# A change to a kernel

A Trainium2 kernel in raw Bass. Each change is traced through the code before it is run; then its result is given, and at the end why.

## The inputs

The reference program's inputs, by name, type and shape:

~~~text
L0_attn_x: float32 [2, 1024, 128]
L0_attn_Wq: float32 [128, 128]
L0_attn_bq: float32 [128]
L0_attn_Wk: float32 [128, 128]
L0_attn_bk: float32 [128]
L0_attn_Wv: float32 [128, 128]
L0_attn_bv: float32 [128]
L0_attn_Wa: float32 [16, 128]
L0_attn_ba: float32 [16]
L0_attn_Wb: float32 [16, 128]
L0_attn_bb: float32 [16]
L0_attn_conv_q: float32 [128, 1, 4]
L0_attn_conv_k: float32 [128, 1, 4]
L0_attn_conv_v: float32 [128, 1, 4]
L0_attn_Wo: float32 [128, 128]
L0_attn_bo: float32 [128]
L0_ffn_w_gate: float32 [352, 128]
L0_ffn_w_up: float32 [352, 128]
L0_ffn_w_down: float32 [128, 352]
L1_attn_Wqkv: float32 [128, 384]
L1_attn_bqkv: float32 [384]
L1_attn_Wproj: float32 [128, 128]
L1_attn_bproj: float32 [128]
L1_ffn_gate_w: float32 [128, 8]
L1_ffn_sh_gate: float32 [128, 256]
L1_ffn_sh_up: float32 [128, 256]
L1_ffn_sh_down: float32 [256, 128]
L1_ffn_rt_gate: float32 [8, 128, 256]
L1_ffn_rt_up: float32 [8, 128, 256]
L1_ffn_rt_down: float32 [8, 256, 128]
~~~

## The kernel

This version passes the check below. Parts that the changes do not touch are left out, as marked.

~~~python
import concourse.bass as bass
from concourse import mybir
from contextlib import ExitStack
F32 = mybir.dt.float32
BF16 = mybir.dt.bfloat16
I32 = mybir.dt.int32
ALU = mybir.AluOpType
ACT = mybir.ActivationFunctionType
AX = mybir.AxisListType
BATCH, SEQ, D = 2, 1024, 128
TOKENS = BATCH * SEQ
P = 128
# ... lines 13 to 21 left out
EXPERTS = 8
SLOTS = TILES + EXPERTS - 1
def wait(eng, sem, value):
    if not isinstance(value, int) or value > 0:
        eng.wait_ge(sem, value)
class Chain:
    def __init__(self, eng, sem):
        self.eng, self.sem, self.n = eng, sem, 0
    def mark(self, instruction):
        instruction.then_inc(self.sem, 1)
        self.n += 1
        return self.n
    def link(self, instruction):
        self.mark(instruction)
        self.eng.wait_ge(self.sem, self.n)
class Kernel:
    def __init__(self, nc, ctx):
        self.nc, self.ctx, self.stage = nc, ctx, 0
        self.x = self.sb("residual", [P, TILES, D])
        self.stats = self.sb("ln_stats", [P, TILES, 6])
        self.eps = self.sb("ln_eps", [P, 1])
        self.ident = self.sb("ident", [P, P])
        self.stage_sems = None
        self.s_ident = self.sem("s_ident")
# ... lines 46 to 48 left out
    def tile_stats(self, first, count):
        for t in range(first, first + count):
            ins = self.nc.vector.bn_stats(self.stats[:, t, :], self.x[:, t, :])
        return ins
# ... lines 53 to 56 left out
    def sem(self, name):
        if self.stage_sems is None:
            return self.ctx.enter_context(self.nc.semaphore(name))
        self.stage_sems.append(self.nc.alloc_semaphore(name=name))
        return self.stage_sems[-1]
# ... lines 62 to 68 left out
def keep_busy(k, bank, count):
    for _ in range(count):
        k.nc.tensor.matmul(bank, k.ident[:, :], k.ident[:, :].unsqueeze(1).to_broadcast([P, BANK // P, P]), start=True, stop=True)
class Norm:
    def __init__(self, k, tag, ctx, xn=None):
        self.k, self.nc = k, k.nc
        self.stats = k.stats
# ... lines 76 to 80 left out
        self.s_var = k.sem(f"s_var{tag}")
        self.s_std = k.sem(f"s_std{tag}")
        self.s_rstd = k.sem(f"s_rstd{tag}")
        self.s_xn = k.sem(f"s_xn{tag}")
    def on_vector_stats(self, ch):
# ... lines 86 to 91 left out
        nc.vector.scalar_tensor_tensor(tmp[:, 4, :], tmp[:, 3, :], D / 4, tmp[:, 2, :], ALU.mult, ALU.add).then_inc(self.s_var, 1)
# ... lines 93 to 104 left out
class Quant:
# ... lines 106 to 121 left out
    def on_vector(self, ch, src, slot, s_y, halves=False):
# ... lines 123 to 129 left out
        if not halves:
            nc.vector.scalar_tensor_tensor(self.y[:, slot, :], xs, ONE_BELOW, magic, ALU.mult, ALU.add).then_inc(s_y, 1)
            return
        at = [self.half(s) for s in range(2)]
        nc.vector.scalar_tensor_tensor(self.y[:, slot, at[0]], xs[:, at[0]], ONE_BELOW, magic[:, at[0]], ALU.mult, ALU.add).then_inc(s_y, 1)
# ... lines 135 to 144 left out
class Prepare:
    WIDTH = 6 * D + FF
    def __init__(self, k, a, delta, gu, ctx):
# ... lines 148 to 152 left out
        (self.s_x, self.s_w, self.s_dve, self.s_y, self.s_round, self.s_wq, self.s_tp, self.s_ready) = (
            k.sem(n) for n in ("s_x", "s_w", "s_wdve", "s_wy", "s_wround", "s_wq", "s_wtp", "s_wready"))
# ... lines 155 to 164 left out
    def on_gpsimd(self, pool):
        nc, k = self.nc, self.k
        nc.gpsimd.memset(k.ident[:, :], 0.0).then_inc(k.s_ident, 1)
# ... lines 168 to 202 left out
def fp4_ffn(k, tag, a, moe=None, delta=None, causal=None):
# ... lines 204 to 209 left out
    with ExitStack() as ctx:
# ... lines 211 to 218 left out
        gu = k.ps(f"gu{tag}", [P, 2, 2, BANK], ctx=ctx)
# ... lines 220 to 226 left out
        (s_ldve, s_xdve, s_xy, s_xround, s_xq, s_xtp, s_xqT, s_gu, s_silu, s_h, s_hdve, s_hy, s_hround, s_hq, s_tp, s_hqT,
         s_yd, s_res, s_hq1) = (k.sem(f"{n}{tag}") for n in names)
        with nc.Block() as block:
# ... lines 230 to 239 left out
            def _(dve):
# ... lines 241 to 245 left out
                def quantise_h(j):
                    dve.wait_ge(s_silu, j + 1)
                    nc.vector.tensor_tensor(h[:, :, :], silu[:, :, :], gu[:, :, 1, 0:FF], ALU.mult).then_inc(s_h, 1)
                    dve.wait_ge(s_h, j + 1)
# ... lines 250 to 268 left out
                dve.wait_ge(s_res, PAIRS - 2)
                k.tile_stats(0, 2 * (PAIRS - 2))
                dve.wait_ge(s_res, LAST)
                k.tile_stats(2 * (LAST - 1), 2)
                for n, s in enumerate((1, 0)):
                    dve.wait_ge(s_res, PAIRS + n)
# ... lines 275 to 305 left out
            def _(pe):
# ... lines 307 to 313 left out
                def gate_up(j):
                    pe.wait_ge(s_xqT, j // 2 + 1)
                    wait(pe, s_h, j)
# ... lines 317 to 331 left out
                def residual(j):
                    wait(pe, s_res, j - 1)
# ... lines 334 to 353 left out
                def project_last(s):
                    pe.wait_ge(s_res, LAST - s)
                    nc.tensor.matmul(y[:, s, 0:D], k.ident[:, :], k.x[:, 2 * LAST + s, :], start=True, stop=False, skip_group_check=True)
                    pe.wait_ge(s_hqT, PAIRS + 1 - s)
                    for t, (o, n) in enumerate(KT):
                        ins = nc.tensor.matmul(y[:, s, 0:D], hqT[0:n, s, t, :], k.down_wT[0:n, t, :], start=False, stop=(t == len(KT) - 1),
                                               skip_group_check=True)
# ... lines 361 to 373 left out
                for j in range(PAIRS):
                    if j + 2 < PAIRS:
                        gate_up(j + 2)
                    else:
                        pe.wait_ge(s_h, PAIRS)
# ... lines 379 to 392 left out
            def _(act):
                def columns(g):
                    act.wait_ge(s_xtp, g + 1)
                    nc.scalar.copy(xqT[:, g * XTILES * P:(g + 1) * XTILES * P], tp[:, g % 2, :]).then_inc(s_xqT, 1)
                def gate(j):
                    act.wait_ge(s_gu, j + 1)
                    wait(act, s_h, j)
                    nc.scalar.activation(silu[:, :, :], gu[:, :, 0, 0:FF], ACT.Silu).then_inc(s_silu, 1)
                def residual(j):
                    act.wait_ge(s_yd, j + 1)
                    nc.scalar.copy(k.x[:, 2 * j:2 * j + 2, :].rearrange("p t c -> p (t c)"), y[:, j % 2, 0:2 * D]).then_inc(s_res, 1)
                def hidden_columns(j):
# ... lines 405 to 407 left out
                    nc.scalar.copy(hqT[0:KT[2][1], :, 2, :], tp[0:KT[2][1], :, 2 * P:3 * P]).then_inc(s_hqT, 1)
# ... lines 409 to 428 left out
                for n, s in enumerate((1, 0)):
                    act.wait_ge(s_tp, PAIRS + n)
                    nc.scalar.copy(hqT[:, s, 0:2, :].rearrange("p s c -> p (s c)"), tp[:, s, 0:2 * P])
                    nc.scalar.copy(hqT[0:KT[2][1], s, 2, :], tp[0:KT[2][1], s, 2 * P:3 * P]).then_inc(s_hqT, 1)
                for n, s in enumerate((1, 0)):
                    act.wait_ge(s_yd, PAIRS + n)
                    nc.scalar.copy(k.x[:, 2 * LAST + s, :], y[:, s, 0:D]).then_inc(s_res, 1)
# ... lines 436 to 443 left out
class Delta:
    def __init__(self, k, ctx):
# ... lines 446 to 459 left out
        self.s_mask, self.s_maskv, self.s_w = k.sem("s_mask"), k.sem("s_maskv"), k.sem("s_dw")
# ... lines 461 to 483 left out
    def on_vector(self, dve):
        nc, k = self.nc, self.k
        dve.wait_ge(k.s_ident, 2)
        nc.vector.tensor_reduce(self.channel[:, :], k.ident[:, :].rearrange("p (h e) -> p e h", e=DH), AX.X,
                                ALU.add).then_inc(self.s_maskv, 1)
# ... lines 489 to 524 left out
def delta_front(k, delta, kT, decay, nab, bv, qpad, qdiag, xnT):
# ... lines 526 to 528 left out
    GROUP = BANK // P
# ... lines 530 to 535 left out
    with ExitStack() as ctx:
# ... lines 537 to 552 left out
        (s_ldve, s_tp, s_xT, s_pad, s_sel, s_g, s_diag, s_pj, s_used, s_dve, s_cvk, s_key, s_sqk, s_cvv, s_cvlast, s_value, s_ss, s_rt,
         s_inv, s_back, s_fin) = (k.sem(n) for n in (
             "s_dldve", "s_dtp", "s_dxT", "s_dpad", "s_sel", "s_dg", "s_diag", "s_dpj", "s_used", "s_ddve", "s_cvk", "s_dkey",
             "s_sqk", "s_cvv", "s_cvlast", "s_value", "s_ss", "s_rt", "s_inv", "s_back", "s_dfin"))
        with nc.Block() as block:
# ... lines 558 to 569 left out
            def _(pe):
# ... lines 571 to 600 left out
                def key_factors(c):
# ... lines 602 to 606 left out
                    ins.then_inc(s_back, 1)
# ... lines 608 to 633 left out
            def _(act):
                def columns(g):
                    act.wait_ge(s_tp, g + 1)
                    nc.scalar.copy(xnT[:, g * BANK:(g + 1) * BANK], tp[:, g % 2, :]).then_inc(s_xT, 1)
# ... lines 638 to 657 left out
                for j in range(TAPS):
                    nc.scalar.activation(diag[:, j, :], k.ident[:, :], ACT.Identity, scale=delta.taps[:, V, j:j + 1]).then_inc(s_diag, 1)
# ... lines 660 to 686 left out
            def _(dve):
# ... lines 688 to 721 left out
                def scale_keys(c):
                    dve.wait_ge(s_back, c + 1)
# ... lines 724 to 741 left out
def delta_scan(k, delta, hist, qT, kT, decay, nab, bv, s1, qpad, qdiag, xnT):
# ... lines 743 to 749 left out
    with ExitStack() as ctx:
# ... lines 751 to 759 left out
        s_made, s_taken, s_square, s_qsum, s_qroot, s_qn = (
            k.sem(n) for n in ("s_query_made", "s_query_taken", "s_square", "s_qsum", "s_qroot", "s_qn"))
# ... lines 762 to 766 left out
        s_init, s_key, s_kk, s_cross, s_ga, s_aa, s_ub = (
            k.sem(n) for n in ("s_init", "s_key", "s_kk", "s_cross", "s_ga", "s_aa", "s_ub"))
        s_prod, s_sum, s_u, s_y, s_w, s_o1, s_o2, s_dec, s_added, s_state, s_kept = (
            [k.sem(f"{n}{kind}") for kind in range(2)]
# ... lines 771 to 781 left out
        with nc.Block() as block:
            @block.gpsimd
            def _(pool):
# ... lines 785 to 790 left out
                def add_first(kind, p):
                    pool.wait_ge(s_dec[kind], p + 1)
                    pool.wait_ge(s_o1[kind], p + 1)
                    nc.gpsimd.tensor_tensor(decayed[:, kind], decayed[:, kind], outer1[:, kind], ALU.add).then_inc(s_added[kind], 1)
                nc.gpsimd.memset(start[:, OWN], 0.0).then_inc(s_init, 1)
                nc.gpsimd.tensor_copy(start[:, THROUGH], delta.channel[:, :].unsqueeze(2).to_broadcast([P, DH, NC])).then_inc(s_init, 1)
                def join_own(p):
                    pool.wait_ge(s_added[OWN], p + 1)
                    pool.wait_ge(s_o2[OWN], p + 1)
                    nc.gpsimd.tensor_tensor(hist[:, OWN, p], decayed[:, OWN], outer2_own[:, :, :], ALU.add).then_inc(s_state[OWN], 1)
# ... lines 801 to 814 left out
            def _(act):
                nc.scalar.copy(ga[:, :, 1, :], by_pair(decay[:, :, :])[:, :, 1, :]).then_inc(s_ga, 1)
                for p in range(PAIRS):
                    for kind in (THROUGH, OWN):
                        act.wait_ge(s_w[kind], p + 1)
                        nc.scalar.copy(s1[:, kind, p, :], sums[:, kind, 2 if kind == OWN else 1, 0, :]).then_inc(s_kept[kind], 1)
# ... lines 821 to 840 left out
            def _(pe):
# ... lines 842 to 847 left out
                def add_rows(kind, p):
                    pe.wait_ge(s_prod[kind], p + 1)
                    wait(pe, s_kept[kind], p)
                    for e in range(DH):
                        ins = nc.tensor.matmul(sums[:, kind, 0], k.ident[:, :], prod[:, kind, e // HALF, :, e % HALF, :],
# ... lines 853 to 892 left out
                for p in range(PAIRS):
# ... lines 894 to 902 left out
                    elif p + 1 < PAIRS:
                        for _ in range(3):
                            nc.tensor.matmul(query[:, P:], k.ident[:, :], k.ident[:, :].unsqueeze(1).to_broadcast([P, BANK // P - 1, P]),
                                             start=True, stop=True)
                        query_sums(12, TILES).then_inc(s_qsum, 1)
                    else:
                        pe.wait_ge(s_o2[THROUGH], PAIRS - 1)
                        pe.wait_ge(s_o2[OWN], PAIRS - 1)
                        keep_busy(k, keys[:, 0, 0].rearrange("p t e n -> p (t e n)"), 5)
            @block.vector
            def _(dve):
# ... lines 914 to 919 left out
                def weights(kind, p):
# ... lines 921 to 925 left out
                    if kind == OWN:
                        u = sums[:, kind, 2]
                        nc.vector.tensor_tensor(u, sums[:, kind, 1], bv[:, two, :], ALU.add).then_inc(s_ub, 1)
# ... lines 929 to 932 left out
                    nc.vector.tensor_tensor(wt[:, kind, 2, :], u[:, 1, :], wt[:, kind, 0, :], ALU.add).then_inc(s_w[kind], 1)
# ... lines 934 to 941 left out
                def join_through(p):
                    dve.wait_ge(s_o2[THROUGH], p + 1)
                    dve.wait_ge(s_added[THROUGH], p + 1)
                    nc.vector.tensor_tensor(hist[:, THROUGH, p], decayed[:, THROUGH], outer2[:, THROUGH], ALU.add).then_inc(s_state[THROUGH], 1)
# ... lines 946 to 967 left out
                nc.vector.tensor_scalar(delta.q_norm[:, 1, :], delta.q_norm[:, 0, :], NORM_EPS, None, ALU.add).then_inc(s_qn, 1)
                dve.wait_ge(s_qn, 1)
                nc.vector.reciprocal(delta.q_scale[:, :], delta.q_norm[:, 1, :])
def delta_starts(k, delta, hist, first, qT, qa, decay, s1, qw, z, zT, za, zw, spare):
# ... lines 972 to 977 left out
    with ExitStack() as ctx:
# ... lines 979 to 982 left out
        S = k.sb("S", [P, 2, BATCH, P], ctx=ctx)
        psR = k.ps("psR", [P, 2, BANK // P, P], ctx=ctx)
        psS = k.ps("psS", [P, 2, BANK // P, P], ctx=ctx)
        s_qa = k.sem("s_qa")
        s_ends, s_fin, s_chain, s_R, s_T, s_S, s_z, s_cleared, s_early = (
            k.sem(n) for n in ("s_ends", "s_fin2", "s_chain", "s_R", "s_T", "s_S", "s_z", "s_first_cleared", "s_early"))
        by_chunk = hist[:, :, LAST].rearrange("p k e (b n) -> p k b n e", b=BATCH)
        with nc.Block() as block:
# ... lines 991 to 1008 left out
            def _(pe):
                def turned_own(c, b):
                    nc.tensor.transpose(psR[:, c % 2, b, :], fin[:, c % RING, 0, b, :], k.ident[:, :])
                def add_through(c, b):
                    return nc.tensor.matmul(psR[:, c % 2, b, :], fin[:, c % RING, 1, b, :], R[:, c % 2, b, :],
                                            start=False, stop=True, skip_group_check=True)
# ... lines 1015 to 1020 left out
                keep_busy(k, psS[:, 0].rearrange("p n c -> p (n c)"), 2)
                for c in range(CHUNKS):
# ... lines 1023 to 1032 left out
                    for b in range(BATCH):
                        ins = nc.tensor.transpose(psS[:, c % 2, b, :], R[:, c % 2, b, :], k.ident[:, :])
# ... lines 1035 to 1059 left out
            def _(act):
                def spread(c):
                    if c >= RING:
                        act.wait_ge(s_chain, c - RING + 1)
                    if c >= DIRECT:
                        act.wait_ge(s_ends, 2)
                        nc.scalar.copy(fin[:, c % RING].rearrange("p k b (h e) -> p (k b) h e", e=DH),
                                       ends[:, c].rearrange("p k b e -> p (k b) e").unsqueeze(2).to_broadcast([P, 2 * BATCH, HEADS, DH])
                                       ).then_inc(s_fin, 1)
                    else:
                        for kind in range(2):
                            nc.scalar.copy(fin[:, c % RING, kind].rearrange("p b (h e) -> p b h e", e=DH),
# ... lines 1072 to 1074 left out
                for c in range(CHUNKS):
# ... lines 1076 to 1080 left out
                    nc.scalar.copy(S[:, c % 2], psS[:, c % 2, 0:BATCH]).then_inc(s_S, 1)
                    if c - CHUNKS // 2 - 3 in EARLY_Z:
                        act.wait_ge(s_z, CHUNKS // 2)
                        nc.scalar.copy(*z_group(z, zT, c - CHUNKS // 2 - 3)).then_inc(s_early, 1)
# ... lines 1085 to 1094 left out
def delta_out(k, delta, hist, first, z, kT, decay, w1, qw, zT, za, zw, oT, spare):
# ... lines 1096 to 1103 left out
    with ExitStack() as ctx:
        ps = k.ps("out_ps", [P, NB, 2, PAIRS, PERB], ctx=ctx)
        through = k.sb("through", [P, 2, LAST, DH, PERB], ctx=ctx)
        extra = spare[:, 0:8, :].rearrange("p t n -> p (t n)").rearrange("p (a q n) -> p a q n", a=2, q=PAIRS)
        s_joined = k.sem("s_joined")
        s_res, s_z, s_za, s_first, s_weighed, s_ready, s_dots, s_extra, s_o, s_copied, s_y = (
            k.sem(n) for n in ("s_dres", "s_zcopied", "s_za", "s_first", "s_weighed", "s_ready", "s_dots", "s_extra", "s_o", "s_ocopied", "s_y"))
# ... lines 1111 to 1115 left out
        with nc.Block() as block:
# ... lines 1117 to 1123 left out
            def _(pe):
# ... lines 1125 to 1134 left out
                def add_extra(n):
                    c = ORDER[n]
                    pe.wait_ge(s_extra, n + 1)
                    nc.tensor.matmul(ps[:, c, 0], k.ident[:, :], extra[:, n % 2], start=False, stop=True).then_inc(s_o, 1)
# ... lines 1139 to 1167 left out
            def _(dve):
                for n, c in enumerate(ORDER):
# ... lines 1170 to 1177 left out
                    nc.vector.tensor_tensor(first[:, 1:, :, at], first[:, 1:, :, at], through[:, n % 2], ALU.add).then_inc(s_joined, 1)
                    nc.vector.tensor_tensor(late, late, spread(by_pair(zT[:, :, :])[:, :, 1, at], PAIRS), ALU.mult).then_inc(s_weighed, 1)
                    if n >= 1:
                        dve.wait_ge(s_weighed, n + 1)
                        nc.vector.tensor_tensor(hist[:, 0, :, :, at], hist[:, 0, :, :, at], late, ALU.add).then_inc(s_ready, 1)
# ... lines 1183 to 1186 left out
                    nc.vector.tensor_tensor(extra[:, n % 2, 0], extra[:, n % 2, 0], za[:, 0, at], ALU.add).then_inc(s_extra, 1)
                for n, c in enumerate(ORDER):
                    dve.wait_ge(s_y, n + 1)
                    for t in range(PER_TILE * c, PER_TILE * (c + 1)):
                        ins = nc.vector.scalar_tensor_tensor(k.x[:, t, :], z[:, t * P:(t + 1) * P], delta.q_scale[:, t:t + 1], k.x[:, t, :],
                                                             ALU.mult, ALU.add)
                    ins.then_inc(s_res, 1)
                    dve.wait_ge(s_res, n + 1)
                    k.tile_stats(PER_TILE * c, PER_TILE)
            @block.scalar
            def _(act):
                for c in LATE_Z:
                    nc.scalar.copy(*z_group(z, zT, c)).then_inc(s_z, 1)
                for n, c in enumerate(ORDER):
                    act.wait_ge(s_o, n + 1)
                    to = oT[:, c * BANK:(c + 1) * BANK].rearrange("p (n q t) -> p t q n", t=2, q=PAIRS)
                    for t in range(2):
                        ins = nc.scalar.copy(to[:, t], ps[:, c, t])
# ... lines 1205 to 1207 left out
class Moe:
    def __init__(self, k, ctx):
# ... lines 1210 to 1212 left out
        self.gu = k.sb("m_gu", [P, EXPERTS, 2 * INNER], ctx=ctx)
# ... lines 1214 to 1219 left out
        self.slot = k.sb("m_slot", [P, SLOTS], ctx=ctx)
        self.edge = k.sb("m_edge", [P, SLOTS], ctx=ctx)
        self.lane = k.sb("m_lane", [P, P], BF16, ctx=ctx)
        self.spare = k.sb("m_spare", [P, SLOTS], ctx=ctx)
        self.row = k.sb("m_row", [P, 1], ctx=ctx)
        self.ordinal = k.sb("m_ordinal", [P, TILES], BF16, ctx=ctx)
        self.s_w, self.s_c = k.sem("s_mw"), k.sem("s_mc")
        self.LOADS = 7
    def on_sync(self, k, sp, w):
# ... lines 1229 to 1232 left out
        for m, name in enumerate(("rt_gate", "rt_up")):
            sp.dma_start(self.gu[:, :, m * INNER:(m + 1) * INNER], w[name].rearrange("e p i -> p e i")).then_inc(self.s_w, 16)
# ... lines 1235 to 1251 left out
def moe_ffn(k, moe, rows_dram, result_dram, tag, out=None):
    nc = k.nc
    NB = TOKENS // BANK
    GROUP = BANK // P
    ET = [P, EXPERTS, TILES]
    with ExitStack() as ctx:
# ... lines 1258 to 1266 left out
        ended = f("ended", [P, SLOTS, EXPERTS])
        owner, owner2 = f("owner", [P, SLOTS]), f("owner2", [P, SLOTS])
        which = f("which", [P, SLOTS], I32)
        low, high, whole = f("low", [P, TILES]), f("high", [P, TILES]), f("whole", [P, TILES], I32)
        in_slot = f("in_slot", [P, TILES, SLOTS])
        number = f("number", [P, TILES, 2, SLOTS], BF16)
        in_lane = f("in_lane", [P, TILES, P], BF16)
        filled, vacant = f("filled", [P, SLOTS]), f("vacant", [P, SLOTS])
        source, target = f("source", [P, SLOTS], I32), f("target", [P, SLOTS], I32)
        rows, results = f("rows", [P, SLOTS, D]), f("results", [P, SLOTS, D])
        rowsT, silu, h, hT = f("rowsT", [P, 2, P]), f("r_silu", [P, 2, INNER]), f("r_h", [P, 2, INNER]), f("r_hT", [P, 2, INNER])
        back = f("back", [P, TILES, D])
        bank = k.ps(f"m_bank{tag}", [P, 8, BANK], ctx=ctx)
        shared_gu = bank[:, 0:4, :].rearrange("p (h m) c -> p h m c", m=2)
        shared_y = bank[:, 4:6, :]
        logits, counts, numbers = bank[:, 6, :], bank[:, 7, :], bank[:, 6, 0:2 * SLOTS]
        gu, tph, y, tpx = bank[:, 0:2, :], bank[:, 2:4, :], bank[:, 4:6, :], bank[:, 6:8, :]
        names = ("s_ndve", "s_ntp", "s_xnT", "s_lg", "s_top", "s_score", "s_hot", "s_cnt", "s_rdve", "s_xs", "s_kept", "s_slot", "s_number", "s_lane",
                 "s_found", "s_filled", "s_source", "s_target", "s_which", "s_sgu", "s_ssilu", "s_sh", "s_sy", "s_sres")
        (s_ndve, s_tp, s_xnT, s_lg, s_top, s_score, s_hot, s_cnt, s_dve, s_xs, s_kept, s_slot, s_number, s_lane, s_found, s_filled, s_source,
         s_target, s_which, s_sgu, s_ssilu, s_sh, s_sy, s_sres) = (k.sem(f"{n}{tag}") for n in names)
        names = ("s_added", "s_tx", "s_xT", "s_rgu", "s_rsilu", "s_rh", "s_th", "s_hT", "s_ry", "s_rres", "s_stored", "s_out")
        s_added, s_tx, s_xT, s_gu, s_silu, s_h, s_th, s_hT, s_y, s_res, s_stored, s_out = (k.sem(f"{n}{tag}") for n in names)
        s_rows = [k.sem(f"s_rows{j}{tag}") for j in range(SLOTS)]
        s_back = [k.sem(f"s_back{n}{tag}") for n in range(4)]
        te = logits[:, 0:TILES * EXPERTS].rearrange("p (t e) -> p t e", e=EXPERTS)
        within, totals = (counts[:, n * BANK // 2:n * BANK // 2 + TILES * EXPERTS].rearrange("p (e t) -> p e t", t=TILES) for n in range(2))
# ... lines 1294 to 1299 stand in the diff
                for g in range(NB):
                    sp.wait_ge(s_xs, GROUP * (g + 1))
                    sp.dma_start(by_partition(rows_dram)[:, GROUP * g:GROUP * (g + 1), :], xs[:, GROUP * g:GROUP * (g + 1), :]).then_inc(s_kept, 16)
                sp.wait_ge(s_stored, 16 * SLOTS)
                for g in range(4):
                    sp.dma_start(back[:, 4 * g:4 * g + 4, :], by_partition(result_dram[0:TOKENS, :])[:, 4 * g:4 * g + 4, :]).then_inc(s_back[g], 16)
                if out is not None:
                    for g in range(4):
                        sp.wait_ge(s_added, g + 1)
                        sp.dma_start(out.rearrange("b (t p) c -> p (b t) c", p=P)[:, 4 * g:4 * g + 4, :], k.x[:, 4 * g:4 * g + 4, :]
# ... lines 1310 to 1312 left out
            def _(pool):
                pool.wait_ge(s_slot, 1)
                nc.gpsimd.tensor_tensor(number[:, :, 1, :], in_slot[:, :, :], wide(moe.ordinal[:, :], [P, TILES, SLOTS]), ALU.mult
# ... lines 1316 to 1318 left out
                for j in range(SLOTS):
# ... lines 1320 to 1322 left out
                for j in range(SLOTS):
                    pool.wait_ge(s_res, j + 1)
                    nc.gpsimd.indirect_dma_start(out=result_dram[:, :],
                                                 out_offset=bass.IndirectOffsetOnAxis(ap=target[:, j:j + 1], axis=0),
                                                 in_=results[:, j, :], in_offset=None).then_inc(s_stored, 16)
            @block.tensor
            def _(pe):
                def turn(g):
                    for t in range(GROUP * g, GROUP * (g + 1)):
                        pe.wait_ge(ln.s_xn, t + 1)
                        ins = nc.tensor.transpose(shared_gu[:, g // 2, g % 2, (t % GROUP) * P:(t % GROUP + 1) * P], ln.xn[:, t, :], k.ident[:, :])
# ... lines 1334 to 1371 left out
                def to_columns(j):
# ... lines 1373 to 1377 left out
                    nc.tensor.transpose(tpx[:, j % 2, 0:P], rows[:, j, :], k.ident[:, :]).then_inc(s_tx, 1)
                def gate_up(j):
                    pe.wait_ge(s_xT, j + 1)
                    if j >= 2:
                        pe.wait_ge(s_h, j - 1)
                    else:
                        pe.wait_ge(s_sh, HALVES * NB)
                    nc.tensor.matmul(gu[:, j % 2, :], rowsT[:, j % 2, :], moe.gu[:, bass.ds(owner[j], 1), :],
                                     start=True, stop=True).then_inc(s_gu, 1)
                def turn_h(j):
                    pe.wait_ge(s_h, j + 1)
                    if j >= 2:
                        pe.wait_ge(s_hT, j - 1)
                    for t in range(HALVES):
                        ins = nc.tensor.transpose(tph[:, j % 2, t * P:(t + 1) * P], h[:, j % 2, t * P:(t + 1) * P], k.ident[:, :])
                    ins.then_inc(s_th, 1)
                def down(j, e):
                    pe.wait_ge(s_hT, j + 1)
                    if j >= 2:
                        pe.wait_ge(s_res, j - 1)
# ... lines 1398 to 1405 left out
                keep_busy(k, shared_y[:, 0, :], 2)
# ... lines 1407 to 1432 left out
                gate_up(0)
                for j in range(SLOTS):
                    if j + 1 < SLOTS:
                        gate_up(j + 1)
                    if j + 2 < SLOTS:
                        to_columns(j + 2)
                        owner[j + 2] = expert_of(j + 2)
                    if j >= 1:
                        down(j - 1, owner.pop(j - 1))
# ... lines 1442 to 1449 stand in the diff
                    act.wait_ge(s_tx, j + 1)
                    if j >= 2:
                        act.wait_ge(s_gu, j - 1)
                    nc.scalar.copy(rowsT[:, j % 2, :], tpx[:, j % 2, 0:P]).then_inc(s_xT, 1)
                def hidden_columns(j):
                    act.wait_ge(s_th, j + 1)
                    if j >= 2:
                        act.wait_ge(s_y, j - 1)
                    nc.scalar.copy(hT[:, j % 2, :], tph[:, j % 2, 0:INNER]).then_inc(s_hT, 1)
# ... lines 1459 to 1465 left out
                for g in range(NB):
                    act.wait_ge(s_tp, g + 1)
                    nc.scalar.copy(xnT[:, g * BANK:(g + 1) * BANK], shared_gu[:, g // 2, g % 2, :]).then_inc(s_xnT, 1)
# ... lines 1469 to 1480 left out
                for n in range(HALVES + 1, NB * HALVES):
                    shared_act(n)
                columns(0)
                columns(1)
                for j in range(SLOTS):
                    act.wait_ge(s_gu, j + 1)
                    if j >= 2:
                        act.wait_ge(s_h, j - 1)
                    nc.scalar.activation(silu[:, j % 2, :], gu[:, j % 2, 0:INNER], ACT.Silu).then_inc(s_silu, 1)
# ... lines 1490 to 1495 stand in the diff
                def shared_hidden(n):
                    dve.wait_ge(s_ssilu, n + 1)
                    if n >= 2:
                        dve.wait_ge(s_sy, n // 2)
                    nc.vector.tensor_tensor(shared_hT[:, n % 2, :], shared_silu[:, n % 2, :], shared_gu[:, n % 2, 1, :], ALU.mult
                                            ).then_inc(s_sh, 1)
                def shared_residual(c):
                    dve.wait_ge(s_sy, c + 1)
                    xr = k.x[:, GROUP * c:GROUP * (c + 1), :].rearrange("p t c -> p (t c)")
                    nc.vector.scalar_tensor_tensor(xr, shared_y[:, c % 2, :], 0.5, xr, ALU.mult, ALU.add).then_inc(s_sres, 1)
# ... lines 1506 to 1515 left out
                def sorted_place():
                    dve.wait_ge(s_cnt, 1)
                    dve.wait_ge(s_hot, 1)
                    ch.link(nc.vector.tensor_tensor_scan(flat(upto[:, :, :]), flat(moe.going[:, :, :]), flat(totals), 0.0, ALU.mult, ALU.add))
                    ch.mark(nc.vector.tensor_tensor(rank[:, :, :], upto[:, :, :], within, ALU.add))
                    ch.link(nc.vector.tensor_tensor(more[:, :, :], wide(upto[:, :, TILES - 1], ET),
                                                    moe.full[:, :].unsqueeze(1).to_broadcast(ET), ALU.is_gt))
                    ch.link(nc.vector.tensor_reduce(needed[:, :], more[:, :, :], AX.X, ALU.add))
                    ch.link(nc.vector.tensor_tensor_scan(ends[:, :], moe.ones[:, 0:EXPERTS], needed[:, :], 0.0, ALU.mult, ALU.add))
                    ch.link(nc.vector.tensor_tensor(begins[:, :], ends[:, :], needed[:, :], ALU.subtract))
                    ch.link(nc.vector.scalar_tensor_tensor(place[:, :, :], wide(begins[:, :], ET), float(P), rank[:, :, :], ALU.mult, ALU.add))
                    ch.link(nc.vector.tensor_tensor(picked[:, :, :], place[:, :, :], onehot[:, :, :], ALU.mult))
                    ch.link(nc.vector.tensor_reduce(spot[:, :], by_tile(picked), AX.X, ALU.add))
                def slot_and_lane():
# ... lines 1530 to 1533 left out
                    nc.vector.tensor_tensor(in_slot[:, :, :], wide(high[:, :], [P, TILES, SLOTS]),
                                            moe.edge[:, :].unsqueeze(1).to_broadcast([P, TILES, SLOTS]), ALU.is_equal).then_inc(s_slot, 1)
# ... lines 1536 to 1539 left out
                def sources():
                    dve.wait_ge(s_found, 1)
                    nc.vector.tensor_reduce(filled[:, :], numbers.rearrange("p (a s) -> p s a", a=2), AX.X, ALU.add).then_inc(s_filled, 1)
                    dve.wait_ge(s_filled, 1)
                    nc.vector.tensor_scalar(source[:, :], filled[:, :], -1.0, 0.0, ALU.add, ALU.max).then_inc(s_source, 1)
                def targets():
                    ch.link(nc.vector.scalar_tensor_tensor(vacant[:, :], filled[:, :], 0.0, moe.spare[:, :], ALU.is_equal, ALU.mult))
                    nc.vector.scalar_tensor_tensor(target[:, :], filled[:, :], -1.0, vacant[:, :], ALU.add, ALU.add).then_inc(s_target, 1)
                def slot_experts():
                    ch.link(nc.vector.tensor_tensor(ended[:, :, :], ends[:, :].unsqueeze(1).to_broadcast([P, SLOTS, EXPERTS]),
                                                    wide(moe.slot[:, :], [P, SLOTS, EXPERTS]), ALU.is_le))
                    ch.link(nc.vector.tensor_reduce(owner[:, :], ended[:, :, :], AX.X, ALU.add))
                    ch.link(nc.vector.tensor_scalar(owner2[:, :], owner[:, :], EXPERTS - 1.0, None, ALU.min))
# ... lines 1553 to 1559 stand in the diff
                chosen_expert()
                for n in range(HALVES):
                    shared_hidden(n)
                sorted_place()
                slot_and_lane()
                sources()
                for n in range(HALVES, NB * HALVES):
                    shared_hidden(n)
                    if n == HALVES + 1:
# ... lines 1569 to 1571 left out
                        shared_residual(n // 2 - 1)
                shared_residual(NB - 1)
                for j in range(SLOTS):
                    dve.wait_ge(s_silu, j + 1)
                    if j >= 2:
                        dve.wait_ge(s_th, j - 1)
                    nc.vector.tensor_tensor(h[:, j % 2, :], silu[:, j % 2, :], gu[:, j % 2, INNER:2 * INNER], ALU.mult).then_inc(s_h, 1)
                    if j >= 2:
                        result(j - 2)
# ... lines 1581 to 1593 stand in the diff
STORED = (((0, 2), (1, 3)), ((0, 3), (0, 1)))
GATHERED = (((0, 2), (0, 4)), ((2, 4), (0, 4)))
ROWS = [[slot for first, end in ranges for slot in range(first, end)] for ranges in STORED]
ORDER = [[rows[n] for first, end in ranges for n in range(first, end)] for rows, ranges in zip(ROWS, GATHERED)]
PRODUCTS = 6
MAXROW = PRODUCTS * DH
HALFP = P // BATCH
SCALE = float(DH) ** -0.5
MASKED = -1e30
# ... lines 1603 to 1631 left out
def half_of(u, half):
    out = []
    for j, par, f, o, n in pieces_of(u)[1]:
        low, high = (0, BANK) if half is None else (half * BANK // 2, (half + 1) * BANK // 2)
# ... lines 1636 to 1665 left out
class CausalWeights:
    LOADS = 6
    def __init__(self, k, ctx):
# ... lines 1669 to 1672 left out
        self.s_w = k.sem("s_cw")
# ... lines 1674 to 1680 left out
def causal_attention(k, weights, parts_dram, tag="_c"):
# ... lines 1682 to 1686 left out
    with ExitStack() as ctx:
# ... lines 1688 to 1714 left out
        bank = k.ps("c_bank", [P, 8, BANK], ctx=ctx)
        ln = Norm(k, tag, ctx)
        O, tm = bank[:, 6, :], bank[:, 7, :].bitcast(BF16)
        s_w = weights.s_w
        (s_ldve, s_t, s_xT, s_qk, s_hi, s_rest, s_mid, s_lo, s_v, s_vcopy, s_set, s_fill, s_bias, s_ones, s_fresh) = (
            k.sem(n) for n in ("s_cldve", "s_ct", "s_cxT", "s_qk", "s_hi", "s_rest", "s_mid", "s_lo", "s_v",
                               "s_vcopy", "s_cset", "s_cfill", "s_cbias", "s_cones", "s_cfresh"))
        s_out = k.sem("s_parts")
        s_gat = [k.sem(f"s_gather{g}") for g in range(len(GROUPS))]
        (s_mx, s_nm, s_neg, s_split, s_ms, s_tm, s_tme, s_row, s_st, s_pt, s_mk, s_av, s_ot, s_den, s_rec, s_bc, s_yn,
         s_y) = (
            k.sem(n) for n in ("s_mx", "s_nm", "s_neg", "s_split", "s_ms", "s_tm", "s_tme", "s_row", "s_st", "s_pt",
                               "s_mk", "s_av", "s_ot", "s_den", "s_crec", "s_bc", "s_yn", "s_cy"))
        s_yt = [k.sem("s_yt0"), k.sem("s_yt1")]
        s_sum = k.sem("s_csum")
        NOUT = 8
        def slot_of(x):
            return bank[:, 2 * ring[x][0]:2 * ring[x][0] + 2, :]
        def free_slot(eng, x):
            before = ring[x][1]
            if before is not None:
# ... lines 1736 to 1757 left out
        with nc.Block() as block:
# ... lines 1759 to 1806 left out
            def _(pool):
# ... lines 1808 to 1817 left out
                nc.gpsimd.tensor_copy(sel[:, :, :, :], k.ident[:, :].rearrange("p (h s) -> p s h", s=DH).unsqueeze(3).to_broadcast(
# ... lines 1819 to 1834 left out
                def add_bias():
                    pool.wait_ge(s_w, 6 * 16)
                    pool.wait_ge(ln.s_xn, TILES)
                    nc.gpsimd.tensor_tensor(k.x[:, :, :], k.x[:, :, :], wide[:, 1, :].unsqueeze(1).to_broadcast([P, TILES, D]),
                                            ALU.add).then_inc(s_bias, 1)
                def split(h):
# ... lines 1841 to 1848 left out
                    nc.gpsimd.tensor_tensor(q[:, :, 0, :], nm, z, ALU.add).then_inc(s_split, 1)
# ... lines 1850 to 1852 left out
                    nc.gpsimd.tensor_tensor(q[:, :, 1, :], lf, z, ALU.add).then_inc(s_split, 1)
# ... lines 1854 to 1875 left out
            def _(dve):
# ... lines 1877 to 1884 left out
                for n in range(NQK):
# ... lines 1886 to 1889 left out
                    nc.vector.scalar_tensor_tensor(rest[:, n % RING, :], bank[:, 4 + n % RING, :], bias[:, m:m + 1],
                                                   part(n, SLOT[m][0]), ALU.add, ALU.subtract).then_inc(s_rest, 1)
# ... lines 1892 to 1895 left out
                for g in range(4):
                    dve.wait_ge(s_v, g + 1)
                    b, j0 = g * 4 // QT, g * 4 % QT
                    nc.vector.tensor_tensor(V[:, b, j0:j0 + 4, :, 0:DH], bank[:, g, :].rearrange("p (j h d) -> p j h d", j=4, d=DH),
                                            wide[:, 0, :].rearrange("p (h d) -> p h d", d=DH).unsqueeze(1).to_broadcast([P, 4, HEADS, DH]),
                                            ALU.add).then_inc(s_vcopy, 1)
# ... lines 1902 to 1917 left out
                for b in range(BATCH):
                    for par in range(2):
# ... lines 1920 to 1922 left out
                        nc.vector.tensor_tensor(y, y, bank[:, g, :].rearrange("p (n c) -> p n c", c=P), ALU.mult).then_inc(s_yn, 1)
                for g in range(4):
                    dve.wait_ge(s_y, g + 1)
                    for t in range(4 * g, 4 * g + 4):
                        ins = nc.vector.bn_stats(k.stats[:, t, :], bank[:, 4 + g, (t % 4) * D:(t % 4 + 1) * D])
                    ins.then_inc(s_sum, 1)
            @block.scalar
            def _(act):
                def columns(c):
                    act.wait_ge(s_t, c + 1)
                    nc.scalar.copy(xnT[:, c * BANK:(c + 1) * BANK], bank[:, c, :]).then_inc(s_xT, 1)
# ... lines 1934 to 1936 left out
                for n in range(NQK):
# ... lines 1938 to 1941 left out
                    nc.scalar.activation(part(n, SLOT[m][0]), bank[:, 4 + r, :], ACT.Identity, bias=bias[:, m:m + 1]).then_inc(s_hi, 1)
# ... lines 1943 to 1948 left out
                def rows_out(h):
                    act.wait_ge(s_tm, h + 1)
                    wait(act, s_row, 16 * BATCH * h)
                    nc.scalar.copy(nrows[:, :], tm[0:BATCH * PARTS * QT, 0:P]).then_inc(s_tme, 1)
                def copy_out(h):
                    act.wait_ge(s_av, (h + 1) * len(VALUES))
                    wait(act, s_yt[h % 2], 16 * NOUT * (h // 2))
                    nc.scalar.copy(OT[:, h % 2, :], O).then_inc(s_ot, 1)
# ... lines 1957 to 1972 left out
                for g in range(4):
                    act.wait_ge(s_sum, g + 1)
                    nc.scalar.copy(k.x[:, 4 * g:4 * g + 4, :].rearrange("p t c -> p (t c)"), bank[:, 4 + g, :])
            @block.tensor
            def _(pe):
                def turn_tiles(c):
                    for t in range(4 * c, 4 * c + 4):
                        pe.wait_ge(ln.s_xn, t + 1)
                        o = PLACE[t % QT] % HALFQ * P
                        ins = nc.tensor.transpose(bank[:, c, o:o + P], ln.xn[:, t, :], k.ident[:, :])
                    ins.then_inc(s_t, 1)
                def project(c):
                    pe.wait_ge(s_xT, c + 1)
                    for m in range(2):
                        n = 2 * c + m
                        wait(pe, s_rest, n - RING + 1)
                        nc.tensor.matmul(bank[:, 4 + n % RING, :], wqkv[:, m * D:(m + 1) * D], xnT[:, c * BANK:(c + 1) * BANK],
                                         start=True, stop=True).then_inc(s_qk, 1)
                keep_busy(k, bank[:, 7, :], 2)
# ... lines 1992 to 1997 left out
                for t in range(TILES):
                    o = (t // QT * QT + PLACE[t % QT]) * P
                    ins = nc.tensor.matmul(bank[:, t // 4, (t % 4) * D:(t % 4 + 1) * D], xnT[:, o:o + P], wqkv[:, 2 * D:],
# ... lines 2001 to 2008 left out
                def max_item(m):
# ... lines 2010 to 2015 left out
                    for n, end in zip(starts, starts[1:] + [HALFQ]):
                        i, spot = blocks[n]
                        for b in range(BATCH):
                            at = slice(HALFP * b, HALFP * b + MAXROW)
                            ins = nc.tensor.matmul(out[:, b, n * P:end * P], QA[at, h, PLACE[i] * P:(PLACE[i] + 1) * P],
                                                   KA[at, h, spot * P:(spot + end - n) * P], start=True, stop=True, skip_group_check=True)
                    for n, (i, spot) in enumerate(blocks):
                        if spot == PLACE[i]:
                            for s in range(2):
                                for b in range(BATCH):
                                    at = slice(HALFP * b, HALFP * (b + 1))
                                    ins = nc.tensor.matmul(out[:, b, n * P:(n + 1) * P], idm[at, s, :], future[at, s, :],
                                                           start=False, stop=s == 1, skip_group_check=True)
# ... lines 2029 to 2048 left out
                def value_group(a):
# ... lines 2050 to 2056 left out
                    for k, u, (j, par, f, o, n) in sorted(todo, key=lambda x: x[0]):
                        for b in range(BATCH):
                            g = 2 * par + b
                            ins = nc.tensor.matmul(O[32 * g:32 * g + DH + 1, f * P:f * P + n], V[:, b, j, h, :], PT[:, u % PRING, b, o:o + n],
                                                   start=(a % len(VALUES) == 0), stop=(a % len(VALUES) == len(VALUES) - 1), skip_group_check=True)
# ... lines 2062 to 2080 left out
                for g in range(4):
                    nc.tensor.matmul(bank[:, 4 + g, :], k.ident[:, :], k.x[:, 4 * g:4 * g + 4, :].rearrange("p t c -> p (t c)"),
                                     start=True, stop=False, skip_group_check=True)
                keep_busy(k, bank[:, 0, :], 3)
                pe.wait_ge(s_rec, 1)
                for b in range(BATCH):
                    for par in range(2):
                        g = 2 * par + b
                        for half in range(2):
                            ins = nc.tensor.matmul(bank[:, g, half * 2 * P:(half + 1) * 2 * P], sel[:, 2 * g + half].rearrange("p h d -> p (h d)"),
# ... lines 2091 to 2149 left out
~~~

## The check

Each version is built for the chip and then run in the instruction-level simulator with its race detector on. The run must end, and the outputs must be finite and agree with the reference within bounds. A version can fail by a data race, a semaphore race, a deadlock, NaN or inf, wrong values, a read of memory that it has not written, or a refusal by the build. The simulator fills memory that was never written with NaN and refuses most reads of bytes that still belong to an earlier tile.

## Change 1, to the kernel above

~~~diff
--- before.py
+++ after.py
@@ -1294,6 +1294,7 @@
         flat = lambda ap: ap.rearrange("p e t -> p (e t)")
         by_tile = lambda t: t[:, :, :].rearrange("p e t -> p t e")
         wide = lambda t, shape: t.unsqueeze(2).to_broadcast(shape)
+        group_of_x = lambda g: k.x[:, 4 * g:4 * g + 4, :].rearrange("p t c -> p (t c)")
         with nc.Block() as block:
             @block.sync
             def _(sp):
@@ -1442,8 +1443,17 @@
                     turn_h(j)
                 down(SLOTS - 1, owner.pop(SLOTS - 1))
                 if out is None:
+                    pe.wait_ge(s_h, SLOTS)
+                    pe.wait_ge(s_hT, SLOTS)
+                    for g in range(4):
+                        nc.tensor.matmul(bank[:, g, :], k.ident[:, :], group_of_x(g), start=True, stop=False, skip_group_check=True)
+                    pe.wait_ge(s_res, SLOTS)
                     pe.wait_ge(s_stored, 16 * SLOTS)
-                    keep_busy(k, gu[:, 0, :], 5)
+                    keep_busy(k, bank[:, 4, :], 3)
+                    for g in range(4):
+                        pe.wait_ge(s_back[g], 16)
+                        nc.tensor.matmul(bank[:, g, :], k.ident[:, :], back[:, 4 * g:4 * g + 4, :].rearrange("p t c -> p (t c)"),
+                                         start=False, stop=True, skip_group_check=True).then_inc(s_added, 1)
             @block.scalar
             def _(act):
                 def columns(j):
@@ -1490,6 +1500,10 @@
                     if j + 2 < SLOTS:
                         columns(j + 2)
                     hidden_columns(j)
+                if out is None:
+                    for g in range(4):
+                        act.wait_ge(s_added, g + 1)
+                        nc.scalar.copy(group_of_x(g), bank[:, g, :])
             @block.vector
             def _(dve):
                 ch = Chain(dve, s_dve)
@@ -1553,7 +1567,7 @@
                     nc.vector.tensor_copy(which[:, :], owner2[:, :]).then_inc(s_which, 1)
                 def result(j):
                     dve.wait_ge(s_y, j + 1)
-                    nc.vector.tensor_copy(results[:, j, :], y[:, j % 2, 0:D]).then_inc(s_res, 1)
+                    nc.vector.tensor_scalar(results[:, j, :], y[:, j % 2, 0:D], 0.5, None, ALU.mult).then_inc(s_res, 1)
                 ln.on_vector_stats(Chain(dve, s_ndve))
                 ln.on_vector_rstd(dve)
                 ln.on_vector_apply(dve)
@@ -1581,13 +1595,14 @@
                 result(SLOTS - 2)
                 result(SLOTS - 1)
                 for g in range(4):
-                    dve.wait_ge(s_back[g], 16)
-                    xr = k.x[:, 4 * g:4 * g + 4, :].rearrange("p t c -> p (t c)")
-                    nc.vector.scalar_tensor_tensor(xr, back[:, 4 * g:4 * g + 4, :].rearrange("p t c -> p (t c)"), 0.5, xr,
-                                                   ALU.mult, ALU.add).then_inc(s_added, 1)
                     if out is None:
                         dve.wait_ge(s_added, g + 1)
-                        k.tile_stats(4 * g, 4)
+                        for t in range(4 * g, 4 * g + 4):
+                            nc.vector.bn_stats(k.stats[:, t, :], bank[:, g, (t % 4) * D:(t % 4 + 1) * D])
+                    else:
+                        dve.wait_ge(s_back[g], 16)
+                        nc.vector.tensor_tensor(group_of_x(g), group_of_x(g), back[:, 4 * g:4 * g + 4, :].rearrange("p t c -> p (t c)"),
+                                                ALU.add).then_inc(s_added, 1)
 QT = SEQ // P
 PARTS = 3
 SLOT = ((1, 0, 2), (0, 2, 1))
~~~

### Trace

1. The hunks in order.
   - Hunk 1 adds the lambda `group_of_x(g)`, a [P, 512] view of four tiles of `k.x`.
   - Hunk 2 (PE, `out is None`) adds waits on `s_h`, `s_hT`, `s_res` and `s_back`. It adds four identity matmuls of `k.x` into banks 0 to 3, moves the filler to bank 4, and adds four matmuls of `back` that increment `s_added`.
   - Hunk 3 (ACT, `out is None`) adds four copies of banks 0 to 3 into `k.x`, each after `s_added`.
   - Hunk 4 (DVE) makes `result(j)` scale by 0.5 from `y` into `results`.
   - Hunk 5 (DVE, `out is None`) replaces the residual add and `tile_stats` with `bn_stats` from banks 0 to 3. For `out` given it uses a plain add that increments `s_added`.

2. Hunk 1, shapes. `k.x` is [P, 16, 128], so `k.x[:, 4 * g:4 * g + 4, :]` flattens to 512 fp32 columns, one 2 KiB bank. For g = 0, 1 and 3 the tiles are 0..3, 4..7 and 12..15. TILES is 2048/128 = 16, so all tiles are covered. The lambda is defined before the engine blocks that call it. This closes.

3. Hunk 2, are banks 0 and 1 free when the matmuls of `k.x` overwrite them? `gu = bank[:, 0:2, :]` is read by ACT in `nc.scalar.activation(silu..., gu[:, j % 2, 0:INNER]...)` and by DVE in the `h` product, which increments `s_h`. With EXPERTS = 8, SLOTS is 16 + 8 - 1 = 23. The DVE product for j waits for `s_silu` at j + 1, so `pe.wait_ge(s_h, SLOTS)`, that is 23, covers the last reads by both engines, for j = 21 in bank 1 and j = 22 in bank 0. That wait closes the question.

4. Are banks 2 and 3 free? `tph = bank[:, 2:4, :]` is written by PE transposes and read by ACT in `hidden_columns(j)`, which increments `s_hT`. The wait `s_hT >= 23` follows the last read, of bank 2 for j = 22. The `shared_gu` use of banks 0 to 3 ended earlier: `gate_up` for the first two slots waits for `s_sh` at `HALVES * NB`.

5. Is `k.x` final when PE reads it? Its last earlier writer in this stage is `shared_residual(NB - 1)` on DVE, which stands before the 23 `h` products. The Trainium skill's PSUM page gives the VectorE queue as strict FIFO, but its VectorE page warns that the drain does not make a dependent read safe without a semaphore. Here PE waits for 23 increments, the last made by an instruction 23 or more products later. Bank 4 and 5 reuse by `down` would also need the shared residuals finished; the lines holding that wait are left out. The printed lines show no writer of `k.x` after the residuals other than the new ACT copies, so nothing printed turns this into a fault.

6. The filler now writes `bank[:, 4, :]`, which is `y[:, 0, :]`. The last reader is `result(22)`, since 22 % 2 is 0, and it increments `s_res` to 23. `pe.wait_ge(s_res, SLOTS)` precedes the filler, so it closes. The filler's `start=True` clears written bits in bank 4 only, so the open groups in banks 0 to 3 keep theirs, by the zero-region rule of the Trainium skill's PSUM page.

7. Accumulation. For each g the first matmul uses `start=True, stop=False` over the whole bank, the second `start=False, stop=True` over the same 512 columns. The sum is x plus back. `ident` is [P, P] and the operands are fp32 in SBUF with fp32 output, so the operands are legal. The two-step form matches the residual seed in `causal_attention`.

8. `back` before its read: SP loads group g and increments `s_back[g]` by 16; PE waits for `s_back[g]` at 16. SP itself waits for `s_stored` at 16 * 23 = 368, which follows the scatter of all slots. There is no cycle: the scatter needs `s_res`, which needs `s_y`, and all `down` matmuls precede the new PE waits. DVE reaches its `s_added` wait only after `result(SLOTS - 1)`; ACT reaches its own only after `hidden_columns(22)`. No deadlock is found.

9. Hunk 4: `results = 0.5 * y`, scattered, loaded into `back`, then added unscaled on either path. The old form was 0.5 * back + x, so the value agrees. `tensor_scalar` reads one PSUM operand and writes SBUF, which is legal for VectorE. The old synchronisation is kept on the `out` path: DVE waits for `s_back[g]`, increments `s_added`, and SP waits for g + 1 before storing.

10. `s_added` has one incrementing engine on each path: PE when `out is None`, DVE otherwise. Thresholds 1, 2, 3 and 4 match four ordered increments. PE matmuls complete in program order by the Trainium skill, so `s_added >= g + 1` means bank g is complete. No semaphore race appears.

11. ACT overwrites `k.x` group g after `s_added >= g + 1`. PE's read of that group came in an earlier matmul, so write after read closes. The new DVE loop reads PSUM rather than `k.x`, so it does not race with ACT in SBUF.

12. Now the two readers of each bank. ACT runs `act.wait_ge(s_added, g + 1)` then `nc.scalar.copy(group_of_x(g), bank[:, g, :])`. DVE runs `dve.wait_ge(s_added, g + 1)` then four `nc.vector.bn_stats(k.stats[:, t, :], bank[:, g, (t % 4) * D:(t % 4 + 1) * D])`. Does anything order ACT's read of bank g against DVE's? For g = 0 both wake at the value 1. ACT's copy carries no increment, and the DVE `bn_stats` carries none either. The same holds for g = 1, 2 and 3.

13. Are two reads harmless? The Trainium skill's PSUM page states that ScalarE reading and VectorE reading one bank and quadrant together raises a collision, reads against reads included, even at disjoint columns, and that the colliding reads return wrong data. Both reads here cover all 128 partitions, so every quadrant is shared. ACT streams 512 columns while DVE streams four times 128, so overlap is expected when both are waiting on the same increment.

14. Could one engine be reliably late? For g = 0 ACT and DVE have both finished their slot work: PE's `s_added` follows `s_res` at 23, the full scatter and the load of `back`. Both are parked on the same wait. For later g, PE's wait is on a separate DMA, and nothing holds either reader back from the other. The kernel's own causal tail shows the contrasting form: DVE `bn_stats` ends with `ins.then_inc(s_sum, 1)` and ACT does `act.wait_ge(s_sum, g + 1)` before it copies the same bank. The new code has no such link.

15. Remaining places. PE writes bank g + 1 while the readers are on bank g, a different bank. The next use of the banks lies after the block, with no printed line that conflicts.

16. Weighing. Values, counts, bank reuse and semaphores hold on the printed lines. The one fault is the unordered ACT and DVE access to banks 0 to 3, met first at g = 0 when both engines are released by one increment. The forecast is a PSUM bank conflict reported as a race; the only doubt is whether the detector counts two reads.

Verdict before the run: it fails with a data race (chance of passing: 10 in 100).

### Result

The version failed with a data race.

~~~text
PsumBankConflict: PSUM bank conflict (core 0): Activation READ(m_bank_m1) and the earlier DVE READ(m_bank_m1) both use PSUM bank 0, partitions 0-31, and nothing orders them: the earlier instruction is DVE instruction #821 and engine Activation is only synchronized with DVE instructions through #817.
Prior Instruction I-6129 : DVE BNStats out=[dt.float32@ln_stats_set+18:[[96, 128], [1, 6]]] in=[dt.float32@m_bank_m1_set+384:[[4096, 128], [1, 128]]] 
Current Instruction I-5878 : ACT TensorCopy wait:S[s_added_m1]>=1 out=[dt.float32@residual_set:[[2048, 128], [1, 512]]] in=[dt.float32@m_bank_m1_set:[[4096, 128], [1, 512]]] 
~~~

## Trying a fix

Steps 12 to 14 found it: the Activation read is the copy of bank 0 for g = 0, and DVE #821 is its fourth `bn_stats`, at offset 384 = 3 * 128. Activation knows DVE only through #817. The repair must order the four `bn_stats` before the copy.

~~~diff
--- before.py
+++ after.py
@@ -1503,5 +1503,5 @@
                 if out is None:
                     for g in range(4):
-                        act.wait_ge(s_added, g + 1)
+                        act.wait_ge(s_res, SLOTS + g + 1)
                         nc.scalar.copy(group_of_x(g), bank[:, g, :])
             @block.vector
@@ -1599,5 +1599,6 @@
                         dve.wait_ge(s_added, g + 1)
                         for t in range(4 * g, 4 * g + 4):
-                            nc.vector.bn_stats(k.stats[:, t, :], bank[:, g, (t % 4) * D:(t % 4 + 1) * D])
+                            ins = nc.vector.bn_stats(k.stats[:, t, :], bank[:, g, (t % 4) * D:(t % 4 + 1) * D])
+                        ins.then_inc(s_res, 1)
                     else:
                         dve.wait_ge(s_back[g], 16)
~~~

The last `bn_stats` of group g raises `s_res` to 23 + g + 1, and ACT waits for that count, so its copy follows both DVE's reads and, through DVE's wait, PE's sum. DVE waits on nothing from ACT here, so no cycle arises. The older waits on `s_res` ask for at most 23 and are met before `s_added` rises, so the extra increments come after them. A left-out line remains the small doubt. Chance of passing: 90 in 100.

The patched version passed the check.

The run confirms that the increment on the fourth `bn_stats` and ACT's wait for `s_res` at 24 to 27 end the conflict; the patched version was not run on a chip. The patch cures the fault. It gives up only the overlap of the two reads of one bank: ACT's copy of bank g may still run beside DVE's reads of bank g + 1. The try's "must" is too strict: the copy could also come first, with DVE waiting for an increment on it, since the rule asks only that the two engines' reads be ordered. The patch does not touch the `out` path.

## Why change 1 failed

The deciding rule, from the Trainium skill's PSUM page, is that two engines on one bank and quadrant need an order even when both read. The previous tail had no such pair: DVE alone added `back` from SBUF into `k.x` and took its own statistics. A run on a chip could give wrong results where the two streams overlap.

The trace in hindsight. The forecast was right. Steps 12 to 14 decided it, and they hold. Step 16's doubt about two reads is settled: the detector counts them. Step 5 rested partly on left-out lines for the reuse of banks 4 and 5; the patched version's clean run raises no fault there.

To carry over. When a change lets a second engine access the same PSUM bank and quadrant, even only to read, check that one engine's completion increment gates the other, directly or through other waits, since a shared wait on the producer leaves two reads of one bank and quadrant unordered.
